# A change to a kernel

A Trainium2 kernel in Tile for eight cores. Each change is traced through the code before it is run; then its result is given, and at the end why.

## The inputs

From the reference program:

~~~python
kernel_name = 'mk_hybrid_d1_jaxref_r8_85cd35'
~~~

The reference program's inputs, by name, type and shape, before any split over the cores:

~~~text
L0_attn_a_x: bfloat16 [2, 2048, 128]
L0_attn_a_Wqkv: bfloat16 [384, 128]
L0_attn_a_Wproj: bfloat16 [128, 128]
L0_attn_a_bproj: bfloat16 [128]
L0_attn_b_W_pe: bfloat16 [8, 62]
L0_attn_b_b_pe: bfloat16 [62]
L0_attn_b_stt_energy: bfloat16 [1, 16, 1, 31]
L0_attn_b_W_fc: bfloat16 [128, 128]
L0_attn_b_gamma: bfloat16 [128]
L0_attn_b_beta: bfloat16 [128]
L0_ffn_ln_gamma: bfloat16 [128]
L0_ffn_ln_beta: bfloat16 [128]
L0_ffn_router_w: bfloat16 [8, 128]
L0_ffn_w12: bfloat16 [8, 1024, 128]
L0_ffn_w3: bfloat16 [8, 128, 512]
~~~

## The kernel

This version passes the check below. Parts that the changes do not touch are left out, as marked.

~~~python
from contextlib import ExitStack, contextmanager
import concourse.bass as bass
from concourse import mybir
from concourse.libnrt import PhysicalAddress, get_dma_mask_from_physical
from concourse.masks import make_identity
from concourse.replica_groups import logical_to_physical_core_id
BF = mybir.dt.bfloat16
F32 = mybir.dt.float32
I32 = mybir.dt.int32
U32 = mybir.dt.uint32
AF = mybir.ActivationFunctionType
ALU = mybir.AluOpType
AX = mybir.AxisListType
ET = mybir.EngineType
ALL = [list(range(8))]
NT = 4
# ... lines 17 to 23 left out
def kernel(tc, ins, outs):
    nc = tc.nc
    ins = {k: v[:] for k, v in ins.items()}
    V, S, G, T = nc.vector, nc.scalar, nc.gpsimd, nc.tensor
    def flat(ap):
        return ap.rearrange("p a b -> p (a b)")
    @contextmanager
    def after(*engines):
        with ExitStack() as st:
            for e in engines:
                prev = next((i for i in reversed(nc.cur_bb.bb.instructions) if i.engine == e), None)
                if prev is not None:
# ... lines 36 to 38 left out
    def ordered(*engines):
# ... lines 40 to 42 left out
        assert nc.cur_bb is bb
        traced = bb.bb.instructions
        start = next(k for k in reversed(range(len(traced))) if traced[k] is last) + 1
# ... lines 46 to 52 left out
    with (
        tc.sbuf_pool(name="const", bufs=1) as cp,
        tc.sbuf_pool(name="work", bufs=2) as wp,
        tc.sbuf_pool(name="one", bufs=1) as op,
        tc.tile_pool(name="dram", bufs=1, space=bass.MemoryType.DRAM) as dp,
        ExitStack() as psum,
    ):
        banks = [psum.enter_context(tc.psum_pool(name=f"bank{i}", bufs=1, reuse_waits="tile")) for i in range(8)]
        class Rot:
            def __init__(self, *idx):
                self.idx, self.k = idx, 0
            def tile(self, shape, dtype, name, tag=None):
                p = banks[self.idx[self.k % len(self.idx)]]
                self.k += 1
                return p.tile(shape, dtype, name=name, tag="bank")
# ... lines 68 to 81 left out
        eps = cp.tile([128, 3], F32, name="eps")
        for i, v in enumerate((1e-5, 1e-10, 1e-6)):
            V.memset(eps[:, i : i + 1], v)
# ... lines 85 to 88 left out
        G.affine_select(out=maskh[:], in_=maskh[:], pattern=[[-8, 16]], compare_op=ALU.is_ge, fill=0.0, base=0, channel_multiplier=1)
        G.affine_select(out=maskh[:], in_=maskh[:], pattern=[[8, 16]], compare_op=ALU.is_ge, fill=0.0, base=7, channel_multiplier=-1)
        mask8 = cp.tile([128, 16, 8], BF, name="mask8")
        G.tensor_copy(mask8[:], maskh[:].unsqueeze(2).broadcast_to([128, 16, 8]))
        pid = G.partition_id()
# ... lines 94 to 100 left out
        G.tensor_copy(q8[:], flat(i84[:]))
        pidf = cp.tile([128, 1], F32, name="pidf")
        G.tensor_copy(pidf[:], r8[:, bass.ds(pid, 1)])
        qf = cp.tile([128, 1], F32, name="qf")
        G.tensor_copy(qf[:], q8[:, bass.ds(pid, 1)])
        b4f = cp.tile([128, 1], F32, name="b4f")
        G.tensor_tensor(b4f[:], pidf[:], qf[:], ALU.subtract)
        b4e = cp.tile([128, 1], F32, name="b4e")
        G.tensor_scalar(b4e[:], b4f[:], 4.0, None, ALU.add)
# ... lines 110 to 113 left out
        G.tensor_tensor(sel_bt[:], sel_bt[:], ge4[:], ALU.mult)
        def stat_tiles(nm):
            return (
                op.tile([128, NT, 6], F32, name=nm + "st"),
                op.tile([128, NT, 2], F32, name=nm + "mv"),
                op.tile([128, NT], F32, name=nm + "rs"),
# ... lines 120 to 123 left out
        def rstd(s, mul, which, a=0, b=NT):
            S.activation(s[2][:, a:b], s[1][:, a:b, 1], AF.Abs_reciprocal_sqrt, bias=eps[:, which : which + 1], scale=mul)
        def preload(func, after):
            d = wp.tile([128, 1], F32, name="dummy")
            S.activation(d[:], after, func)
        def norm(out, xt, s, n, eng=None):
            (eng or V).tensor_scalar(out, xt, s[1][:, n, 0:1], s[2][:, n : n + 1], ALU.subtract, ALU.mult)
        def late_consts(c):
# ... lines 132 to 135 left out
            G.tensor_scalar(pm1f[:], pidf[:], -1.0, None, ALU.add)
            selp = c["selp"] = cp.tile([128, 2, 8], F32, name="selp")
            G.tensor_tensor(selp[:, 0], sel_lt[:], ge4[:], ALU.mult)
            G.tensor_scalar(selp[:, 1], r8[:], pm1f[:], None, ALU.is_lt)
            G.tensor_tensor(selp[:, 1], selp[:, 1], ge4[:], ALU.mult)
            c["par"] = par
            base_s = cp.tile([128, 1], F32, name="base_s")
            G.tensor_scalar(base_s[:], qf[:], 512.0, None, ALU.mult)
# ... lines 144 to 146 left out
            G.tensor_scalar(cntf[:], iu[:], base_s[:], None, ALU.add)
# ... lines 148 to 153 left out
            G.tensor_tensor(wblk[:], wpe_rep[:].unsqueeze(2).broadcast_to([128, 62, 16]), maskh[:].unsqueeze(1).broadcast_to([128, 62, 16]), ALU.mult)
            bpeh = cp.tile([1, 62], BF, name="bpeh")
            G.tensor_copy(bpeh[:, 31:62], bpe_row[:, 31:62])
            G.tensor_scalar(bpeh[:, 0:31], bpe_row[:, 0:31], 0.5, None, ALU.mult)
# ... lines 158 to 165 left out
            c["oall"] = op.tile([128, 8, 2, 256], BF, name="oall")
            c["cid"] = cp.tile([128, 544, 2], BF, name="cid")
            G.memset(c["cid"][:, 542:544, :], 0.0)
        def late_pieces(c):
            rcn = cp.tile([128, 5], F32, name="rcn")
            dg = c["dg"] = cp.tile([128, 5, 128], F32, name="dg")
            zer = cp.tile([128, 1024], BF, name="zer")
            def counts():
                V.reciprocal(rcn[:], c["cntf"][:])
                V.tensor_tensor(rcn[:, 0:1], rcn[:, 0:1], c["posm"][:], ALU.mult)
            def diag(*js):
                def f():
                    for j in js:
                        G.tensor_scalar(dg[:, j, :], identf[:], rcn[:, j : j + 1], None, ALU.mult)
                return f
            def zero():
                G.memset(zer[:], 0.0)
                nc.sync.dma_start(out=c["skew"][:].rearrange("n p c -> p n c"), in_=zer[:].unsqueeze(1).broadcast_to([128, NT, 1024]))
                nc.sync.dma_start(out=c["oall"][:].rearrange("p r a c -> p (r a c)").rearrange("p (u v) -> p u v", u=4), in_=zer[:].unsqueeze(1).broadcast_to([128, 4, 1024]))
            def one(i):
                return lambda: G.tensor_scalar(c["CW"][:, :, :, i, 8:9].rearrange("p a b c -> p (a b) c"), c["cwo"][:].unsqueeze(2), par[:, i : i + 1], None, ALU.mult)
            return {13: counts, 15: diag(0), 17: diag(1), 18: diag(2), 20: diag(3), 22: diag(4), 24: zero, 26: one(0), 28: one(1)}
# ... lines 188 to 196 left out
        with after(ET.SP):
# ... lines 198 to 200 left out
            nc.sync.dma_start(out=lngb_b[:, 0:1], in_=ins["L0_ffn_ln_gamma"].unsqueeze(1))
            nc.sync.dma_start(out=lngb_b[:, 1:2], in_=ins["L0_ffn_ln_beta"].unsqueeze(1))
            nc.sync.dma_start(out=bpe_row[:], in_=ins["L0_attn_b_b_pe"].unsqueeze(0))
            nc.sync.dma_start(out=flat(stt_hk[:]), in_=ins["L0_attn_b_stt_energy"].rearrange("a h b k -> (a b) (h k)").broadcast_to([128, 496]))
            nc.sync.dma_start(out=gb_bc[:, 0, :], in_=ins["L0_attn_b_gamma"].unsqueeze(0).broadcast_to([128, 128]))
            nc.sync.dma_start(out=gb_bc[:, 1, :], in_=ins["L0_attn_b_beta"].unsqueeze(0).broadcast_to([128, 128]))
        W12 = cp.tile([128, 8, 8, 128], BF, name="W12")
        W3 = cp.tile([128, 8, 4, 128], BF, name="W3")
        kve = op.tile([128, 8, 9], F32, name="kve")
        x1 = op.tile([128, NT, 128], F32, name="x1")
        s1 = stat_tiles("m1")
        C = {}
        identf = cp.tile([128, 128], F32, name="identf")
        lngb = cp.tile([128, 2], F32, name="lngb")
        ebase = cp.tile([128, 4], F32, name="ebase")
        onesf = cp.tile([128, 128], F32, name="onesf")
        tri_s = cp.tile([128, 128], BF, name="tri_s")
        tri = cp.tile([128, 128], BF, name="tri")
        sel_lt = cp.tile([128, 8], F32, name="sel_lt")
        wpe_rep = cp.tile([128, 62], BF, name="wpe_rep")
        wfcT = cp.tile([128, 128], BF, name="wfcT")
        rtT = cp.tile([128, 8], BF, name="rtT")
        par = cp.tile([128, 2], F32, name="par")
        alt = cp.tile([1, 2, 128], BF, name="alt")
        def pool_consts():
            make_identity(nc, identf[:])
            G.tensor_copy(lngb[:], lngb_b[:])
            G.memset(onesf[:], 1.0)
            G.memset(ebase[:], 2.718281828459045)
            G.affine_select(out=tri[:], in_=ones[:], pattern=[[1, 128]], compare_op=ALU.is_ge, fill=0.0, base=0, channel_multiplier=-1)
            G.affine_select(out=tri_s[:], in_=ones[:], pattern=[[1, 128]], compare_op=ALU.is_ge, fill=0.0, base=-1, channel_multiplier=-1)
            G.tensor_scalar(sel_lt[:], r8[:], pidf[:], None, ALU.is_lt)
        pp0, pp1, pj0, pj1, pt_ = Rot(0, 1), Rot(3, 4), Rot(2), Rot(5), Rot(6, 7)
        if True:
            wqT = cp.tile([128, 3, 128], BF, name="wqT")
            xn = op.tile([128, NT, 128], BF, name="xn")
            xnT = op.tile([128, 512], BF, name="xnT")
            phik = op.tile([128, NT, 128], BF, name="phik")
            vx = op.tile([128, NT, 129], BF, name="vx")
            phiq = op.tile([128, 512], BF, name="phiq")
            w12m = cp.tile([128, 8, 128], BF, name="w12m")
            w3m = cp.tile([128, 4, 128], BF, name="w3m")
            wprojT = cp.tile([128, 128], BF, name="wprojT")
            kvm = op.tile([128, 16, 8], F32, name="kvm")
            kvs = op.tile([128, 9], F32, name="kvs")
            sa = stat_tiles("a")
            def phi_act(ps):
                e = wp.tile([128, 512], BF, name="phie", bufs=3)[:, 0 : ps.shape[1]]
                S.activation(e, ps, AF.Exp)
                return e
            def phi_dve(out, ps, e):
                V.tensor_scalar(e, e, 1.0, None, ALU.min)
                V.scalar_tensor_tensor(out, ps, 0.0, e, ALU.max, ALU.add)
            with ordered(*STRICT):
                preload(AF.Abs_reciprocal_sqrt, eps[:, 0:1])
                pt = pt_.tile([128, 1024], BF, name="pt", tag="t")
                for j in range(3):
                    T.transpose(pt[:, 128 * j : 128 * j + 128], wq_raw[:, j, :], ident[:])
                S.copy(flat(wqT[:]), pt[:, 0:384])
                V.memset(vx[:, :, 128:129], 1.0)
                for n in range(NT):
                    V.bn_stats(sa[0][:, n, :], xb[:, n, :])
                for n in range(NT):
                    V.bn_aggr(sa[1][:, n, :], sa[0][:, n, :])
                rstd(sa, 1.0, 0)
                preload(AF.Exp, sa[2][:, 0:1])
                ptx = [pt_.tile([128, 1024], BF, name=f"ptx{i}", tag="t") for i in range(2)]
# ... lines 268 to 271 left out
                S.copy(xnT[:, 256:512], ptx[1][:, 0:256])
                kps = [p_.tile([128, 2, 128], F32, name=f"kps{i}", tag="p") for i, p_ in enumerate((pp0, pp1))]
                for n in range(NT):
                    T.matmul(kps[n // 2][:, n % 2, :], xnT[:, 128 * n : 128 * n + 128], wqT[:, 1, :], start=True, stop=True)
                vps = pp0.tile([128, 512], F32, name="vps", tag="p")
                for n in range(NT):
                    T.matmul(vps[:, 128 * n : 128 * n + 128], xnT[:, 128 * n : 128 * n + 128], wqT[:, 2, :], start=True, stop=True)
                ek = [phi_act(flat(kps[i][:])) for i in range(2)]
                S.copy(vx[:, :, 0:128], vps[:].rearrange("p (n c) -> p n c", n=NT))
                for i in range(2):
                    phi_dve(phik[:, 2 * i : 2 * i + 2, :].rearrange("p n c -> p (n c)"), flat(kps[i][:]), ek[i])
                pt12 = pt_.tile([128, 1024], BF, name="pt12", tag="t")
                for e in range(8):
                    T.transpose(pt12[:, 128 * e : 128 * e + 128], w12_raw[:, e, :], ident[:])
                S.copy(flat(w12m[:]), pt12[:])
                qps = pp1.tile([128, 512], F32, name="qps", tag="p")
                T.matmul(qps[:], wqT[:, 0, :], xnT[:], start=True, stop=True)
                kvps = pp0.tile([128, 129], F32, name="kvps", tag="p")
                for n in range(NT):
                    T.matmul(kvps[:], phik[:, n, :], vx[:, n, :], start=(n == 0), stop=(n == NT - 1))
                V.tensor_tensor(kvm[:], kvps[:, 0:128].rearrange("p (h m) -> p h m", m=8), mask8[:], ALU.mult)
                V.tensor_copy(kvs[:, 8:9], kvps[:, 128:129])
                V.tensor_reduce(kvs[:, 0:8], kvm[:].rearrange("p h m -> p m h"), AX.X, ALU.add)
                eq = phi_act(qps[:])
                phi_dve(phiq[:], qps[:], eq)
                pt3 = pt_.tile([128, 1024], BF, name="pt3", tag="t")
# ... lines 298 to 300 left out
                S.copy(flat(w3m[:]), pt3[:, 0:512])
                S.copy(wprojT[:], pt3[:, 512:640])
                preload(AF.Abs_reciprocal_sqrt, eps[:, 0:1])
                prj = [p_.tile([128, 2, 128], F32, name=f"prj{i}", tag="prj") for i, p_ in enumerate((pj0, pj1))]
                for n in range(NT):
                    T.matmul(prj[n // 2][:, n % 2, :], ident[:], xb[:, n, :], start=(n % 2 == 0), stop=False, skip_group_check=True)
                for n in range(NT):
                    T.matmul(prj[n // 2][:, n % 2, :], ones[0:1, :], bproj_row[:], start=False, stop=False, skip_group_check=True)
                ptw = pt_.tile([128, 1024], BF, name="ptw", tag="t")
# ... lines 310 to 314 left out
                wrp = pp1.tile([128, 64], F32, name="wrp", tag="p")
                T.matmul(wrp[:, 0:62], flat(rep8[:]), wpe8[:], start=True, stop=True)
                for i in range(2):
                    T.matmul(wrp[:, 62 + i : 63 + i], alt[:, i, :], ones[0:1, 0:1], start=True, stop=True)
                S.copy(wfcT[:], ptw[:, 0:128])
                S.copy(rtT[:], ptw[:, 128:136])
                S.activation(wpe_rep[:, 0:31], wrp[:, 0:31], AF.Copy, scale=0.5)
                S.copy(wpe_rep[:, 31:62], wrp[:, 31:62])
                S.copy(par[:], wrp[:, 62:64])
            with tc.collective(replica_groups=ALL, shared_outs=[W12[:], W3[:], kve[:]], sems=6) as cc:
                s = cc.sems
                def send12(i):
                    cc.remote_dma_broadcast_einops(W12[:, :, 2 * i : 2 * i + 2, :], w12m[:, 2 * i : 2 * i + 2, :], remote_sem=s[i], repeat="R p e f -> S p R e f")
                send12(0)
                cc.remote_dma_broadcast_einops(kve[:], kvs[:], remote_sem=s[5], repeat="R p f -> S p R f")
                cc.remote_dma_broadcast_einops(W3[:], w3m[:], remote_sem=s[4], repeat="R p e f -> S p R e f")
                for i in range(1, 4):
                    send12(i)
                cc.wait_inc(s[5], 16, acquire=[kve[:]])
                with after(ET.Pool):
                    pool_consts()
                    late_consts(C)
                for i in range(4):
                    cc.wait_inc(s[i], 16, acquire=[W12[:, :, 2 * i : 2 * i + 2, :]])
                cc.wait_inc(s[4], 16, acquire=[W3[:]])
            def warm(n):
                jk = pt_.tile([128, 1024], BF, name="jk", tag="t")
                for _ in range(n):
                    T.transpose(jk[:, 0:128], ident[:], ident[:])
            with ordered(*STRICT):
                kvt = op.tile([128, 8, 9], F32, name="kvt")
                V.tensor_tensor(kvt[:], kve[:], sel_bt[:].unsqueeze(2).broadcast_to([128, 8, 9]), ALU.mult)
                kvsum = op.tile([128, 9], F32, name="kvsum")
                V.tensor_reduce(kvsum[:], kvt[:].rearrange("p r f -> p f r"), AX.X, ALU.add)
                KS = op.tile([128, 128], BF, name="KS")
                V.tensor_scalar(KS[:], flat(mask8[:]), kvsum[:, 8:9], None, ALU.mult)
                warm(14)
                KV = op.tile([128, 16, 8], BF, name="KV")
                V.tensor_tensor(KV[:], kvsum[:, 0:8].unsqueeze(1).broadcast_to([128, 16, 8]), mask8[:], ALU.mult)
                attT = op.tile([128, 512], BF, name="attT")
                dn, oo = [], []
                for i in range(2):
                    d_ = (pp0, pp1)[i].tile([128, 256], F32, name=f"dn{i}", tag="p")
                    T.matmul(d_[:], KS[:], phiq[:, 256 * i : 256 * i + 256], start=True, stop=True)
                    dn.append(d_)
                for i in range(2):
                    o_ = (pp0, pp1)[i].tile([128, 256], F32, name=f"oo{i}", tag="p")
                    T.matmul(o_[:], flat(KV[:]), phiq[:, 256 * i : 256 * i + 256], start=True, stop=True)
                    oo.append(o_)
                warm(6)
                for i in range(2):
                    cs_ = slice(256 * i, 256 * i + 256)
                    dq = wp.tile([128, 256], F32, name="dq")
                    S.activation(dq[:], dn[i][:], AF.Square, bias=eps[:, 2:3])
                    S.activation(dq[:], dq[:], AF.Abs_reciprocal_sqrt)
                    V.tensor_tensor(attT[:, cs_], oo[i][:], dq[:], ALU.mult)
                    for n in (2 * i, 2 * i + 1):
                        T.matmul(prj[i][:, n % 2, :], attT[:, 128 * n : 128 * n + 128], wprojT[:], start=False, stop=True, skip_group_check=True)
                warm(14)
                for n in range(NT):
                    V.bn_stats(s1[0][:, n, :], prj[n // 2][:, n % 2, :])
                for n in range(NT):
                    V.bn_aggr(s1[1][:, n, :], s1[0][:, n, :])
                rstd(s1, 1.0 + 1e-5, 1)
                preload(AF.Silu, s1[2][:, 0:1])
                xh1 = op.tile([128, NT, 128], F32, name="xh")
                def x1_copy(i):
# ... lines 382 to 451 stand in the diff
                idx = op.tile([128, NT, 2], F32, name="idx")
                oh = op.tile([128, 2, NT, 8], F32, name="oh")
                mask = op.tile([128, NT, 8], BF, name="mask")
                posl = op.tile([128, NT + 1, 8], F32, name="posl")
                cev = op.tile([128, 8, 8], F32, name=nm + "cev")
                d2 = op.tile([128, NT], F32, name="d2")
                sm = op.tile([128, NT], F32, name="sm")
                p12 = op.tile([128, 2, NT], F32, name="p12")
                gw = op.tile([128, 2, NT, 8], F32, name="gw")
                cm = op.tile([128, 8, 8], F32, name="cm")
                pre = op.tile([128, 8], F32, name="pre")
                kept = op.tile([128, NT, 8], F32, name="kept")
                def r_low():
# ... lines 465 to 475 stand in the diff
                    for n in range(NT):
                        V.max_index(sri[:, n, :], srt[:, n, :], lgs[:, n, :])
                    G.tensor_copy(idx[:], sri[:, :, 0:2])
                def r_onehot():
                    V.tensor_tensor(
                        oh[:].rearrange("p k n e -> p n k e"),
                        r8[:].unsqueeze(1).unsqueeze(1).broadcast_to([128, NT, 2, 8]),
                        idx[:].unsqueeze(3).broadcast_to([128, NT, 2, 8]),
                        ALU.is_equal,
# ... lines 485 to 490 stand in the diff
                        G.tensor_scalar(sm[:], d2[:], 1.0, 1e-12, ALU.add, ALU.add)
                    for n in range(NT):
                        T.matmul(cps[:, NT, :], ones[:], mask[:, n, :], start=(n == 0), stop=(n == NT - 1))
                    for n in range(NT):
                        a, b = divmod(n, 2)
                        for m in range(2 * a):
                            T.matmul(cps[:, n, :], ones[:], mask[:, m, :], start=(m == 0), stop=False)
# ... lines 498 to 504 stand in the diff
                        cc.wait_inc(rsem, 16, acquire=[cev[:]])
                def r_gate():
                    V.reciprocal(p12[:, 0], sm[:])
                    G.tensor_tensor(p12[:, 1], d2[:], p12[:, 0], ALU.mult)
                    G.tensor_tensor(gw[:], oh[:], p12[:].unsqueeze(3).broadcast_to([128, 2, NT, 8]), ALU.mult)
                    G.tensor_tensor(gate[:], gw[:, 0], gw[:, 1], ALU.add)
                def r_prefix():
                    G.tensor_tensor(cm[:], cev[:], sel_lt[:].unsqueeze(2).broadcast_to([128, 8, 8]), ALU.mult)
                    V.tensor_reduce(pre[:], cm[:].rearrange("p r e -> p e r"), AX.X, ALU.add)
                    V.tensor_scalar(pre[:], pre[:], -1.0, CAP - 0.5, ALU.mult, ALU.add)
                def r_kept():
# ... lines 516 to 571 stand in the diff
        xh2 = op.tile([128, NT, 128], F32, name="xh2")
        dg = C["dg"]
        pg, pu, pt_, pm = Rot(0, 1), Rot(2, 3), Rot(4, 5), Rot(6, 7)
        with ordered(*STRICT):
            ipss = []
            for h_ in range(2):
                ips = pt_.tile([128, 512], F32, name="ips", tag="m")
                w_ = 512 if h_ == 0 else 128
                T.matmul(ips[:, 0:w_], onesf[:], dg[:].rearrange("p a b -> p (a b)")[:, 512 * h_ : 512 * h_ + w_], start=True, stop=True)
                ipss.append(ips)
            for h_ in range(2):
                w_ = 512 if h_ == 0 else 128
                S.copy(invc[:, 512 * h_ : 512 * h_ + w_], ipss[h_][:, 0:w_])
            preload(AF.Tanh, sb[2][:, 2:3])
            def warm(n):
                jk = pg.tile([128, 1024], BF, name="jk")
                for _ in range(n):
                    T.transpose(jk[:, 0:128], ident[:], ident[:])
            warm(8)
            ybh = op.tile([128, NT, 128], BF, name="ybh")
            ybl = op.tile([128, NT, 128], BF, name="ybl")
            yb = op.tile([128, NT, 128], F32, name="yb")
            x2b = op.tile([128, NT, 128], F32, name="x2b")
            cs = pm.tile([128, 512], F32, name="cs", tag="m")
            for n in range(NT):
                norm(ybh[:, n, :], x2[:, n, :], sb, n)
                a, b = divmod(n, 2)
                if n == 2:
                    for m in range(2):
                        T.matmul(cs[:, 256:512], ybh[:, m, :], ones[:].unsqueeze(1).broadcast_to([128, 2, 128]), start=(m == 0), stop=False)
# ... lines 602 to 606 left out
            with tc.collective(replica_groups=ALL, shared_outs=[te[:]], sems=1) as cc:
                (rsem,) = cc.sems
                cc.remote_dma_broadcast_einops(te[:], tail[:], remote_sem=rsem, repeat="R p f -> S p R f")
                with after(ET.Pool):
                    norm(yb[:, 0, :], x2[:, 0, :], sb, 0, G)
                cc.wait_inc(rsem, 16, acquire=[te[:]])
            gps, dpss, ths, ens = [], [], {}, {}
            def bias_mm(n):
                gp = pg.tile([128, 496], F32, name="gp", tag="g")
                dps = pu.tile([128, 496], F32, name="dps", tag="u")
                T.matmul(gp[:], ones[0:1, :], brow[:, 31:62, :].rearrange("p k h -> p (k h)"), start=True, stop=False)
                T.matmul(dps[:], ones[0:1, :], brow[:, 0:31, :].rearrange("p k h -> p (k h)"), start=True, stop=False)
                gps.append(gp)
                dpss.append(dps)
# ... lines 621 to 626 left out
            V.tensor_tensor(jp[:], te[:, :, 29].unsqueeze(1).broadcast_to([128, 2, 8]), selp[:], ALU.mult)
            V.tensor_reduce(pre2[:], jp[:], AX.X, ALU.add)
            for n in range(NT):
                V.scalar_tensor_tensor(ciT[:, 128 * n : 128 * n + 128], cs[:, 128 * n : 128 * n + 128], pre2[:, 0:1], invc[:, 30 + 128 * n : 158 + 128 * n], ALU.add, ALU.mult)
            vpid = V.partition_id()
            prev = (vpid + 7) % 8
            V.scalar_tensor_tensor(cih[:], te[:, bass.ds(prev, 1), :].rearrange("p a f -> p (a f)"), pre2[:, 1:2], invc[:, 0:30], ALU.add, ALU.mult)
            cidf = cid[:].rearrange("p u i -> p (u i)")
            def windows_pe(hb):
                pw = pt_.tile([128, 8, 128], BF, name="pw", tag="t")
# ... lines 637 to 640 left out
            def windows_act(hb, pw):
                pwv = pw[:].rearrange("p b (i q d) -> p b i q d", i=2, q=8)
                for i in range(2):
                    S.activation(CW[:, 8 * hb : 8 * hb + 8, :, i, 0:8], pwv[:, :, i], AF.Copy, scale=par[:, i : i + 1])
# ... lines 645 to 654 left out
            def e_tanh(n):
                ths[n] = wp.tile([128, 496], BF, name="th")
                S.activation(ths[n][:], gps[n][:], AF.Tanh, scale=0.5)
            def e_mul(n):
                ens[n] = wp.tile([128, 31, 16], BF, name="en", bufs=3)
                V.scalar_tensor_tensor(ens[n][:].rearrange("p k h -> p (k h)"), ths[n][:], 1.0, dpss[n][:], ALU.add, ALU.mult)
            def e_add(n, eng):
                eng.tensor_tensor(ens[n][:], ens[n][:], sttk[:], ALU.add)
            mxs = {}
            def e_max(n):
                mxs[n] = wp.tile([128, 16], BF, name="mx")
                V.tensor_reduce(mxs[n][:], ens[n][:].rearrange("p k h -> p h k"), AX.X, ALU.max)
            def e_sub(n):
                V.tensor_tensor(ens[n][:], ens[n][:], mxs[n][:].unsqueeze(1).broadcast_to([128, 31, 16]), ALU.subtract)
            def e_exp(n):
                we = wp.tile([128, 31, 16], BF, name="we")
                S.activation(we[:].rearrange("p k h -> p (k h)"), ens[n][:].rearrange("p k h -> p (k h)"), AF.Exp)
# ... lines 672 to 674 left out
            def e_read(n):
                Bt = wp.tile([128, 1024], BF, name="Bt", bufs=4)
                with after(ET.SP):
                    nc.sync.dma_start(out=Bt[:], in_=skew[n])
                Bts.append(Bt)
# ... lines 680 to 718 left out
            for n in range(1, NT):
                norm(yb[:, n, :], x2[:, n, :], sb, n, G)
            G.tensor_tensor(ybl[:], yb[:], ybh[:], ALU.subtract)
            G.tensor_tensor(x2b[:], x2[:], gb_bc[:, 1:2, :].broadcast_to([128, NT, 128]), ALU.add)
            fcs = []
            for a in (0, 2):
                fc = (pg if a == 0 else pu).tile([128, 2, 128], F32, name="fc", tag="g")
                for n in (a, a + 1):
                    T.matmul(fc[:, n - a, :], ident[:], ybh[:, n, :], start=(n == a), stop=False, skip_group_check=True)
                    T.matmul(fc[:, n - a, :], ident[:], ybl[:, n, :], start=False, stop=False, skip_group_check=True)
                    fcs.append(fc[:, n - a, :])
            pt_ = Rot(4, 1, 3, 5)
            ats, pos, ptcs = {}, {}, {}
            pair = lambda a: slice(a, a + 2)
            def c_trans(n):
                Bv = Bts[n][:].rearrange("p (j q) -> p q j", q=8)
                ats[n] = []
                for i in range(2):
                    pa = pt_.tile([128, 4, 128], BF, name="pa", tag="t")
                    for q in range(4):
                        T.transpose(pa[:, q, :], Bv[:, 4 * i + q, :], ident[:])
                    at = wp.tile([128, 4, 128], BF, name=f"at{i}", bufs=3)
                    if i == 0:
                        S.copy(at[:], pa[:])
                    else:
                        V.tensor_copy(at[:], pa[:])
                    ats[n].append(at)
            def c_conv(n):
                at = ats[n]
                pos[n] = po = pm.tile([128, 8, 2, 9], F32, name="po", tag="m")
                for q in range(8):
                    for b in range(4):
                        T.matmul(po[32 * b : 32 * b + 32, q].rearrange("p i m -> p (i m)"), at[q // 4][:, q % 4, 32 * b : 32 * b + 32], CW[:, 4 * n + b, q].rearrange("p i m -> p (i m)"), start=True, stop=True, tile_position=(0, 32 * b))
            def c_norm(n):
                po = pos[n]
                rc = wp.tile([128, 8, 2], F32, name="rc")
                V.reciprocal(rc[:], po[:, :, :, 8])
                V.tensor_tensor(cv[:, n, :].rearrange("p (i q d) -> p q i d", i=2, q=8), po[:, :, :, 0:8], rc[:].unsqueeze(3).broadcast_to([128, 8, 2, 8]), ALU.mult)
            def c_ft(n):
                ptcs[n] = pt_.tile([128, 1024], BF, name="ptc", tag="t")
                T.transpose(ptcs[n][:, 0:128], cv[:, n, :], ident[:])
                S.copy(cvT[:, 128 * n : 128 * n + 128], ptcs[n][:, 0:128])
            def c_fm(n):
                a, b = divmod(n, 2)
                T.matmul(fcs[n], cvT[:, 256 * a + b : 256 * a + 256 : 2], wfcT[:], start=False, stop=True, skip_group_check=True)
            def c_stat(a):
# ... lines 765 to 768 left out
                rstd(sc, 1.0, 2, a, a + 2)
            def c_vg(a):
                for n in (a, a + 1):
                    V.scalar_tensor_tensor(vg[:, n, :], fcs[n], sc[1][:, n, 0:1], gb_bc[:, 0, :], ALU.subtract, ALU.mult)
            def c_x3(a):
                for n in (a, a + 1):
                    V.scalar_tensor_tensor(x3[:, n, :], vg[:, n, :], sc[2][:, n : n + 1], x2b[:, n, :], ALU.mult, ALU.add)
            def c_x3s(a):
                for n in (a, a + 1):
                    V.bn_stats(s2[0][:, n, :], x3[:, n, :])
                for n in (a, a + 1):
                    V.bn_aggr(s2[1][:, n, :], s2[0][:, n, :])
                rstd(s2, 1.0 + 1e-5, 1, a, a + 2)
            nbs = op.tile([128, 2, NT], F32, name="nbs")
            def neg_shift(i, st, a):
                V.scalar_tensor_tensor(nbs[:, i, a : a + 2], st[1][:, a : a + 2, 0], -1.0, st[2][:, a : a + 2], ALU.mult, ALU.mult)
            def c_t_act(a):
                neg_shift(0, sc, a)
                tt = op.tile([128, 2, 128], F32, name="tt")
                for n in (a, a + 1):
                    S.activation(tt[:, n - a, :], fcs[n], AF.Identity, bias=nbs[:, 0, n : n + 1], scale=sc[2][:, n : n + 1])
                G.tensor_tensor(tt[:], tt[:], gb_bc[:, 0:1, :].broadcast_to([128, 2, 128]), ALU.mult)
                G.tensor_tensor(x3[:, a : a + 2, :], tt[:], x2b[:, a : a + 2, :], ALU.add)
            def c_xh_act(a):
                neg_shift(1, s2, a)
                for n in (a, a + 1):
                    S.activation(xh2[:, n, :], x3[:, n, :], AF.Identity, bias=nbs[:, 1, n : n + 1], scale=s2[2][:, n : n + 1])
            def c_xh(a):
                for n in (a, a + 1):
                    norm(xh2[:, n, :], x3[:, n, :], s2, n)
            c_trans(0)
            windows_act(1, pw1)
            preload(AF.Abs_reciprocal_sqrt, eps[:, 0:1])
            c_trans(1)
            c_conv(0)
            c_norm(0)
            c_trans(2)
            c_ft(0)
            c_conv(1)
            c_norm(1)
            c_trans(3)
            c_ft(1)
            c_conv(2)
            c_norm(2)
            c_fm(0)
            c_fm(1)
            c_conv(3)
            c_ft(2)
            c_norm(3)
            c_ft(3)
            c_stat(0)
            c_fm(2)
            c_fm(3)
            c_vg(0)
            c_x3(0)
            c_stat(2)
            c_x3s(0)
            c_vg(2)
# ... lines 827 to 841 stand in the diff
                node = arm.node_id_4
                def addr(r):
                    return PhysicalAddress.from_phys(logical_to_physical_core_id(base + r, node), node_id=node)
# ... lines 845 to 854 stand in the diff
~~~

## The check

Each version is built for the chip and then run in the instruction-level simulator with its race detector on. The run must end, and the outputs must be finite and agree with the reference within bounds. A version can fail by a data race, a semaphore race, a deadlock, NaN or inf, wrong values, a read of memory that it has not written, or a refusal by the build. The simulator fills memory that was never written with NaN and refuses most reads of bytes that still belong to an earlier tile. Tile gives a tile its slot at its first write; tiles of one tag take their slots in the order in which the code first writes them, while other ready work may be reordered; a deadlock over slots is found when the kernel is built. The race detector takes semaphore waits and drains, with what follows from them, as order. Queue order serves between TensorE's matmuls and transposes, except in the row-tile case below; on another engine it does not order a compute instruction's write after an earlier compute instruction's read, whatever the distance. It also counts as data races, when nothing orders them, two engines on one PSUM bank and 32-partition quadrant, reads included; two matmuls from different row tiles of one tiling mode into one bank and quadrant; and two Pool instructions in which different Q7 cores both read or both write the same 16 partitions, the cores being counted from each operand's start partition. A wait on an engine's compute instruction covers its earlier compute instructions. Most reads of SBUF or PSUM bytes last written under another tensor's name are refused, padding included.

## Change 1, to the kernel above

~~~diff
--- before.py
+++ after.py
@@ -382,70 +382,67 @@
                     S.copy(x1[:, 2 * i : 2 * i + 2, :], prj[i][:])
                 for n in range(NT):
                     norm(xh1[:, n, :], prj[n // 2][:, n % 2, :], s1, n)
-        def moe(xh, nm, xin, done, hook=None, first=None, act_half=1):
-            pg, pu, pm = Rot(0, 1, 2), Rot(3, 4, 5), Rot(6, 7)
+        def moe(xh, nm, xin, done, hook=None, extra=None, p1_at=2):
+            pg, pu, pm = Rot(0, 1), Rot(2, 3, 4), Rot(5, 6, 7)
+            items = [(e, c, a) for es in ((0, 1), (6, 7)) for a in range(2) for e in es for c in range(4)]
+            items[16:16] = [(e, c, None) for e in range(2, 6) for c in range(4)]
+            unit, at = 0.0, []
+            for it in items:
+                at.append(unit)
+                unit += 1.0 if it[2] is None else 0.5
+            cols = lambda a: slice(0, 512) if a is None else slice(256 * a, 256 * a + 256)
+            tiles = lambda a: range(NT) if a is None else range(2 * a, 2 * a + 2)
             with ordered(*STRICT):
-                ptf = [pm.tile([128, 256], F32, name=f"ptf{i}", tag="m") for i in range(2)]
-                for n in range(NT):
-                    T.transpose(ptf[n // 2][:, 128 * (n % 2) : 128 * (n % 2) + 128], xh[:, n, :], identf[:])
+                ptf = []
                 xT = op.tile([128, 512], BF, name="xT")
                 xTb = op.tile([128, 512], F32, name="xTb")
                 xlo = op.tile([128, 512], BF, name="xlo")
-                for i in range(2):
-                    half = slice(256 * i, 256 * i + 256)
-                    if i == act_half:
-                        S.activation(xT[:, half], ptf[i][:], AF.Identity, bias=lngb[:, 1:2], scale=lngb[:, 0:1])
+                def prep(i):
+                    p = pm.tile([128, 256], F32, name=f"ptf{i}", tag="m")
+                    ptf.append(p)
+                    for n in tiles(i):
+                        T.transpose(p[:, 128 * (n % 2) : 128 * (n % 2) + 128], xh[:, n, :], identf[:])
+                    if i == 0:
+                        S.activation(xT[:, cols(i)], p[:], AF.Identity, bias=lngb[:, 1:2], scale=lngb[:, 0:1])
                     else:
-                        V.tensor_scalar(xT[:, half], ptf[i][:], lngb[:, 0:1], lngb[:, 1:2], ALU.mult, ALU.add)
-                if act_half == 0:
-                    preload(AF.Silu, xT[:, 0:1])
-                if first is not None:
-                    for i in range(2):
-                        first(i)
-                for i in range(2):
-                    G.tensor_scalar(xTb[:, 256 * i : 256 * i + 256], xT[:, 256 * i : 256 * i + 256], lngb[:, 1:2], None, ALU.subtract)
+                        V.tensor_scalar(xT[:, cols(i)], p[:], lngb[:, 0:1], lngb[:, 1:2], ALU.mult, ALU.add)
+                    G.tensor_scalar(xTb[:, cols(i)], xT[:, cols(i)], lngb[:, 1:2], None, ALU.subtract)
+                prep(0)
                 hs, ys, finished = {}, {}, []
                 gate = op.tile([128, NT, 8], F32, name="gate")
                 acc = op.tile([128, NT, 128], F32, name=nm + "acc")
-                def ffn1(k):
-                    e, c = divmod(k, 4)
+                def ffn1(j):
+                    e, c, a = items[j]
+                    t = cols(a)
+                    w = t.stop - t.start
                     g = pg.tile([128, 512], F32, name="g", tag="g")
-                    T.matmul(g[:], W12[:, c, e, :], xT[:], start=True, stop=True)
+                    T.matmul(g[:, 0:w], W12[:, c, e, :], xT[:, t], start=True, stop=True)
                     sg = wp.tile([128, 512], BF, name="sg", bufs=4)
-                    S.activation(sg[:], g[:], AF.Silu)
+                    S.activation(sg[:, 0:w], g[:, 0:w], AF.Silu)
                     u = pu.tile([128, 512], F32, name="u", tag="u")
-                    T.matmul(u[:], W12[:, 4 + c, e, :], xT[:], start=True, stop=True)
-                    if k in (1, 3, 5, 7):
-                        ub = wp.tile([128, 512], BF, name="ub")
-                        S.copy(ub[:], u[:])
-                        u = ub
-                    hs[k] = (sg, u)
-                def hmul(k):
-                    sg, u = hs[k]
-                    h = wp.tile([128, 512], BF, name="h", bufs=9)
-                    V.tensor_tensor(h[:], sg[:], u[:], ALU.mult)
-                    hs[k] = h
-                def ffn2(k):
-                    e, c = divmod(k, 4)
-                    if c == 0:
+                    T.matmul(u[:, 0:w], W12[:, 4 + c, e, :], xT[:, t], start=True, stop=True)
+                    hs[j] = sg[:, 0:w], u[:, 0:w]
+                def hmul(j):
+                    sg, u = hs[j]
+                    h = wp.tile([128, 512], BF, name="h", bufs=10)[:, 0 : u.shape[1]]
+                    V.tensor_tensor(h, sg, u, ALU.mult)
+                    hs[j] = h
+                def ffn2(j):
+                    e, c, a = items[j]
+                    if e not in ys:
                         ys[e] = pm.tile([128, NT, 128], F32, name="y", tag="m")
-                    y = ys[e]
-                    h = hs.pop(k)
-                    for n in range(NT):
-                        T.matmul(y[:, n, :], h[:, 128 * n : 128 * n + 128], W3[:, :, c, 16 * e : 16 * e + 16], start=(c == 0 and n == 0), stop=(c == 3), skip_group_check=True)
-                    if c == 3:
-                        finished.append(e)
-                yws = {}
+                    h = hs.pop(j)
+                    for i, n in enumerate(tiles(a)):
+                        T.matmul(ys[e][:, n, :], h[:, 128 * i : 128 * i + 128], W3[:, :, c, 16 * e : 16 * e + 16], start=(c == 0 and n == 0), stop=(c == 3), skip_group_check=True)
+                    if c == 3 and (e > 5 or a != 0):
+                        finished.append((e, a))
                 def evacuate(e, i):
-                    y = ys[e]
-                    if i == 0:
-                        yws[e] = wp.tile([128, NT, 128], F32, name="yw", bufs=3)
-                    for n in (2 * i, 2 * i + 1):
-                        S.activation(yws[e][:, n, :], y[:, n, :], AF.Copy, scale=gate[:, n, e : e + 1])
-                    if i == 1:
-                        G.tensor_tensor(acc[:], yws[e][:], (xin if e == 0 else acc)[:], ALU.add)
-                lg = pm.tile([128, NT, 8], F32, name="lg", tag="m")
-                cps = pm.tile([128, NT + 1, 8], F32, name="cps", tag="m")
+                    yw = wp.tile([128, 2, 128], F32, name="yw", bufs=4)
+                    for n in tiles(i):
+                        S.activation(yw[:, n % 2, :], ys[e][:, n, :], AF.Copy, scale=gate[:, n, e : e + 1])
+                    ac = acc[:, 2 * i : 2 * i + 2, :]
+                    G.tensor_tensor(ac, yw[:], xin[:, 2 * i : 2 * i + 2, :] if e == 0 else ac, ALU.add)
+                rps = {}
                 lgs = op.tile([128, NT, 8], F32, name="lgs")
                 srt = op.tile([128, NT, 8], F32, name="srt")
                 sri = op.tile([128, NT, 8], U32, name="sri")
@@ -465,11 +462,12 @@
                     for i in range(2):
                         V.scalar_tensor_tensor(xlo[:, 256 * i : 256 * i + 256], ptf[i][:], lngb[:, 0:1], xTb[:, 256 * i : 256 * i + 256], ALU.mult, ALU.subtract)
                 def r_logits():
+                    lg = rps["lg"]
                     for n in range(NT):
                         T.matmul(lg[:, n, :], xT[:, 128 * n : 128 * n + 128], rtT[:], start=True, stop=False)
                         T.matmul(lg[:, n, :], xlo[:, 128 * n : 128 * n + 128], rtT[:], start=False, stop=True)
                 def r_max():
-                    V.tensor_scalar(lgs[:], lg[:], -1e4, 1e4, ALU.max, ALU.min)
+                    V.tensor_scalar(lgs[:], rps["lg"][:], -1e4, 1e4, ALU.max, ALU.min)
                     for n in range(NT):
                         V.max(srt[:, n, :], lgs[:, n, :])
                 def r_index():
@@ -485,6 +483,7 @@
                     )
                     G.tensor_tensor(mask[:], oh[:, 0], oh[:, 1], ALU.add)
                 def r_count():
+                    cps = rps["cps"]
                     with after(ET.Pool):
                         G.tensor_tensor(d2[:], srt[:, :, 1], srt[:, :, 0], ALU.subtract)
                         G.tensor_tensor(d2[:], ebase[:], d2[:], ALU.pow)
@@ -498,7 +497,7 @@
                         T.matmul(cps[:, n, :], (tri if b else tri_s)[:], mask[:, 2 * a, :], start=(a == 0), stop=False)
                         T.matmul(cps[:, n, :], tri_s[:], mask[:, 2 * a + 1, :], start=False, stop=True)
                 def r_exchange():
-                    V.tensor_copy(posl[:], cps[:])
+                    V.tensor_copy(posl[:], rps["cps"][:])
                     with tc.collective(replica_groups=ALL, shared_outs=[cev[:]], sems=1) as cc:
                         (rsem,) = cc.sems
                         cc.remote_dma_broadcast_einops(cev[:], posl[:, NT, :], remote_sem=rsem, repeat="R p f -> S p R f")
@@ -516,56 +515,69 @@
                     V.tensor_tensor(kept[:], posl[:, 0:NT, :], pre[:].unsqueeze(1).broadcast_to([128, NT, 8]), ALU.is_lt)
                     G.tensor_tensor(gate[:], gate[:], kept[:], ALU.mult)
                 steps = {1: [r_low], 2: [r_logits], 3: [r_max], 4: [r_index], 5: [r_onehot], 6: [r_count], 7: [r_exchange], 8: [r_gate], 9: [r_prefix], 10: [r_kept]}
-                todo, k2, freed = [], 0, {-2: 0, -1: 0}
-                for k in range(32 + 4):
-                    if k < 32:
-                        ffn1(k)
-                    for f in steps.get(k, []):
-                        f()
-                    if 1 <= k <= 32:
-                        hmul(k - 1)
+                hook = dict(hook or {})
+                todo, k2, freed = [], 0, {-3: 2, -2: 4, -1: 8}
+                N = len(items)
+                for j in range(N + 10):
+                    if j < N:
+                        k = at[j]
+                        ffn1(j)
+                        for f in (extra or {}).get(j, []):
+                            f()
+                        if j == p1_at:
+                            prep(1)
+                            rps["lg"] = pm.tile([128, NT, 8], F32, name="lg", tag="m")
+                            rps["cps"] = pm.tile([128, NT + 1, 8], F32, name="cps", tag="m")
+                    else:
+                        k = 32 + 0.5 * (j - N)
+                    for t in [t for t in steps if t <= k]:
+                        for f in steps.pop(t):
+                            f()
+                    if 1 <= j <= N:
+                        hmul(j - 1)
                     if k >= 11:
-                        todo += [(e, i) for e in finished if e < 6 for i in range(2)]
-                        finished[:] = [e for e in finished if e >= 6]
-                        if k >= 32 and 6 in finished:
-                            finished.remove(6)
-                            yw = wp.tile([128, NT, 128], F32, name="yw", bufs=3)
-                            for n in (2, 3):
-                                S.activation(yw[:, n, :], ys[6][:, n, :], AF.Copy, scale=gate[:, n, 6:7])
-                            G.tensor_tensor(acc[:, 2:4, :], yw[:, 2:4, :], acc[:, 2:4, :], ALU.add)
-                            for n in (0, 1):
-                                V.scalar_tensor_tensor(acc[:, n, :], ys[6][:, n, :], gate[:, n, 6:7], acc[:, n, :], ALU.mult, ALU.add)
+                        while finished:
+                            e, a = finished.pop(0)
+                            if e < 6:
+                                todo += [(e, 0), (e, 1)]
+                            elif e == 7:
+                                assert not todo
+                                done(a, ys[7], acc, gate)
+                            elif a == 0:
+                                todo.append((6, 0))
+                            else:
+                                for n in tiles(1):
+                                    V.scalar_tensor_tensor(acc[:, n, :], ys[6][:, n, :], gate[:, n, 6:7], acc[:, n, :], ALU.mult, ALU.add)
                         for _ in range(2 if k < 13 else 1):
                             if todo:
                                 e, i = todo.pop(0)
                                 evacuate(e, i)
-                                if i == 1:
-                                    freed[e] = k + 2
+                                if i == 1 or e == 6:
+                                    freed[e] = k + 1.5
                     n2 = 0
-                    while k2 <= min(31, k - (3 if k < 28 else 4)) and (k2 % 4 or freed.get(k2 // 4 - 2, 99) <= k) and (n2 < 2 or k > 29):
+                    lag = 3 if k < 24 else 2
+                    while k2 < min(N, j) and at[k2] <= k - lag and (items[k2][0] in ys or freed.get(items[k2][0] - 3, 99) <= k) and (n2 < 2 or k > 29):
                         ffn2(k2)
                         k2 += 1
                         n2 += 1
-                    if hook and k in hook:
+                    for t in [t for t in hook if t <= k]:
                         with after(ET.Pool, ET.SP):
-                            hook[k]()
-                assert k2 == 32, k2
-                done(ys[7], acc, gate)
+                            hook.pop(t)()
+                assert k2 == N and not finished and not todo, k2
         x2 = op.tile([128, NT, 128], F32, name="x2")
         sb = stat_tiles("b")
-        def done1(y, acc, gate):
-            preload(AF.Abs_reciprocal_sqrt, eps[:, 0:1])
-            def add(n):
+        def done1(a, y, acc, gate):
+            if a:
+                preload(AF.Abs_reciprocal_sqrt, eps[:, 0:1])
+            for n in (2 * a, 2 * a + 1):
                 V.scalar_tensor_tensor(x2[:, n, :], y[:, n, :], gate[:, n, 7:8], acc[:, n, :], ALU.mult, ALU.add)
-            def bn(n):
+            for n in (2 * a, 2 * a + 1):
                 V.bn_stats(sb[0][:, n, :], x2[:, n, :])
-            def ag(n):
+            for n in (2 * a, 2 * a + 1):
                 V.bn_aggr(sb[1][:, n, :], sb[0][:, n, :])
-            for f, n in ((add, 0), (add, 1), (bn, 0), (add, 2), (bn, 1), (ag, 0), (add, 3), (ag, 1), (bn, 2), (bn, 3), (ag, 2), (ag, 3)):
-                f(n)
-                if f is ag and n % 2:
-                    rstd(sb, 1.0, 0, n - 1, n + 1)
-        moe(xh1, "m1", x1, done1, late_pieces(C), x1_copy)
+            if a:
+                rstd(sb, 1.0, 0)
+        moe(xh1, "m1", x1, done1, late_pieces(C), {1: [lambda: x1_copy(0), lambda: x1_copy(1)]}, p1_at=0)
         x3 = op.tile([128, NT, 128], F32, name="x3")
         s2 = stat_tiles("m2")
         tri2, selp, invc, wblk, brow, sttk, _, CW, skew, cid = (C[k] for k in ("tri2", "selp", "invc", "wblk", "brow", "sttk", "par", "CW", "skew", "cid"))
@@ -827,15 +839,17 @@
             c_x3(2)
             c_xh_act(0)
             c_x3s(2)
+            preload(AF.Silu, s2[2][:, 2:3])
+        def finish1():
             c_xh(2)
         ob = op.tile([128, NT, 128], BF, name="ob")
-        def done2(y, acc, gate):
-            for n in range(NT):
+        def done2(a, y, acc, gate):
+            for n in (2 * a, 2 * a + 1):
                 V.scalar_tensor_tensor(ob[:, n, :], y[:, n, :], gate[:, n, 7:8], acc[:, n, :], ALU.mult, ALU.add)
-        moe(xh2, "m2", x3, done2, act_half=0)
+        moe(xh2, "m2", x3, done2, None, {0: [finish1]})
         oall = C["oall"]
         of = outs[0][:].rearrange("b (r a p e) c -> p (b r) a (e c)", r=4, a=2, e=2)
-        with tc.collective(replica_groups=ALL, shared_outs=[oall[:]], sems=2) as cc:
+        with tc.collective(replica_groups=ALL, shared_outs=[oall[:]], sems=4) as cc:
             for arm in tc.SwitchCoreId([ET.Pool]):
                 rank = arm.logical % 8
                 base = arm.logical - rank
@@ -845,10 +859,14 @@
                 def mask(r):
                     return get_dma_mask_from_physical(addr(r).phys, addr(0).phys)
                 root = addr(0)
-                for a in range(2):
-                    cc.remote_dma(oall[:, rank, a], ob[:, 2 * a : 2 * a + 2, :].rearrange("p b c -> p (b c)"), remote_sem=cc.sems[a], pid=root.pnc, routing_id=root.rid, dma_engine_mask=mask(rank))
+                for a in range(2 if rank else 0):
+                    cc.remote_dma(oall[:, rank, a], ob[:, 2 * a : 2 * a + 2, :].rearrange("p b c -> p (b c)"), remote_sem=cc.sems[2 * a + rank // 4], pid=root.pnc, routing_id=root.rid, dma_engine_mask=mask(rank))
                 if rank == 0:
+                    cc.wait_entry_barrier(synchronizes=[])
                     for a in range(2):
-                        cc.wait_inc(cc.sems[a], sum(mask(r).bit_count() for r in range(8)), acquire=[oall[:, :, a]])
+                        for ranks in (range(1, 4), range(4, 8)):
+                            cc.wait_inc(cc.sems[2 * a + ranks[0] // 4], sum(mask(r).bit_count() for r in ranks), acquire=[oall[:, ranks[0] : ranks[-1] + 1, a]])
         for a in range(2):
-            (nc.sync, nc.scalar)[a].dma_start(out=of[:, :, a], in_=oall[:, :, a])
+            (nc.sync, nc.sync)[a].dma_start(out=of[:, 0, a], in_=flat(ob[:, 2 * a : 2 * a + 2, :]))
+            for r0, r1 in ((1, 4), (4, 8)):
+                (nc.sync, nc.scalar)[a and r0 == 4].dma_start(out=of[:, r0:r1, a], in_=oall[:, r0:r1, a])
~~~

### Trace

1. Hunks in order.
   - `moe` signature: `first` becomes `extra`, and `p1_at` is new.
   - PSUM rotation: `pg` goes from banks 0,1,2 to 0,1; `pu` from 3,4,5 to 2,3,4; `pm` from 6,7 to 5,6,7.
   - `items` splits experts 0, 1, 6 and 7 into token halves. `prep(i)` makes `ptf`, `xT` and `xTb` by half.
   - `ffn1`/`hmul`/`ffn2` work on widths of 256 or 512; tag `h` has 10 buffers; `ub` is gone; `yw` becomes [128,2,128] with 4 buffers.
   - `lg` and `cps` are taken through `rps`.
   - The driver loop runs over j with the time k = `at[j]`; `done` is called per half.
   - First call: `x1_copy` moves to `extra` key 1, with `p1_at=0`. Second call: `finish1` at key 0.
   - Output: four semaphores; rank 0 no longer sends to itself; six output DMAs.

2. Items and times. Indices 0..15 are experts 0 and 1 in halves, with `at` 0..7.5; 16..31 are experts 2..5 in full, `at` 8..23; 32..47 are experts 6 and 7 in halves, `at` 24..31.5. N = 48. `items[16:16] = ...` inserts 16 entries after the first 16, so the count agrees.

3. Router steps: `r_low` at j=2 (k=1), `r_logits` at j=4, `r_max` at j=6, `r_count` at j=12, `r_exchange` at j=14, `r_kept` at j=18. In the first call `prep(1)` and the `rps` entries come at j=0; in the second at j=2, before the `steps` loop of the same trip. So `ptf[1]` exists when `r_low` reads it, and `rps["lg"]` before `r_logits`. This closes.

4. `pm` rotation in the first call: `ptf0` bank 5, `ptf1` bank 6, `lg` bank 7, `cps` bank 5, then y0 bank 6, y1 bank 7, y2 bank 5, y3 bank 6. Is each earlier holder done in code order? y0 is first written at j=6 (k=3), and `ptf1`'s last read is `r_low` at j=2. y1 begins at k>=5, after `r_max`. `cps` is first written at j=12, after `r_low`. y2 begins at k>=11, after `r_exchange`. These close. What held banks 5 and 2 before the call is a separate question.

5. Evacuation. From k=11 the halves of experts 0 and 1 go two per trip: `freed[0]` = 12.5 and `freed[1]` = 13.5. y3 starts with item 20 (`at` 12, so k>=15), later than 12.5. At the end, (6,0) and (7,0) finish four items apart, and `todo` is emptied between them, so `assert not todo` holds there.

6. Holders of banks 5 and 2 at entry to the first `moe`. `pj0, pj1` are `Rot(2)` and `Rot(5)`, and `prj = [p_.tile(...) ... enumerate((pj0, pj1))]`: prj[0] is bank 2, prj[1] is bank 5. Every bank pool has `bufs=1`, and every tile has `tag="bank"`, so the next tile of that bank needs the slot back. Its release depends on all accessors of the old tile.

7. Readers of prj: `bn_stats`, the four `norm(xh1...)` calls, and `S.copy(x1[:, 2 * i : 2 * i + 2, :], prj[i][:])` in `x1_copy`. The first two precede the call. `x1_copy` is only defined there and runs from `extra` at j=1: `{1: [lambda: x1_copy(0), lambda: x1_copy(1)]}`.

8. Before the change, did the same overlap exist? There `ptf` lay in banks 6 and 7, and `first(i)` copied x1 before any `ffn1`. Bank 2 was next used by `g` at k=2 and bank 5 by `u` at k=2, both after the copies. So the old order was sound.

9. After the change: `prep(0)` runs before the loop. Its `p = pm.tile(...)` is bank 5, and `T.transpose(p[...], xh[:, n, :], identf[:])` is its first write. That write needs prj[1] released, which needs `x1_copy(1)` on ScalarE. `x1_copy(1)` is issued at j=1, after `S.activation(xT[:, cols(i)], p[:], AF.Identity...)`, which reads that very `p`, and after the Silu of items 0 and 1, which read products of `xT`.

10. Could ScalarE run the copies early? They need only prj, so without an order they could go first. The body stands in `with ordered(*STRICT)`. The definition of STRICT and the chaining lines are left out. The code still points to ScalarE being in it: `preload(AF.Abs_reciprocal_sqrt, eps[:, 0:1])` in `done1` depends on nothing but a constant and would have no place to stay without a program order on ScalarE. With that order the cycle is: transpose into bank 5 waits for the release of prj[1]; the release waits for `x1_copy(1)`; that waits on ScalarE behind the Identity activation; the activation waits for the transpose.

11. A second cycle of the same kind lies on bank 2. `u` of item 0 is the first `pu` tile, bank 2, held by prj[0]. Its matmul waits for `x1_copy(0)`, which sits behind the Silu of item 1, whose `g` matmul follows the `u` matmul of item 0 in TensorE order. Both cycles come from the copies standing behind the banks' reuse.

12. Second call: `finish1` at key 0 writes xh2 for n = 2, 3 from `x3` in SBUF, before `prep(1)` at j=2 transposes them. It holds no PSUM tile. No cycle there.

13. Output: `oall` is written for ranks 1..7 by remote DMA and was zeroed by `zero` at hook 24. `of[:, 0, a]` is read from `ob`, written by `done2`. Semaphores are indexed `2 * a + rank // 4`, 0..3, matching `sems=4`; each wait sums the masks of exactly the ranks that send on it. Nothing fails earlier here.

14. Weighing: the slot cycle on bank 5 is met at the first instruction of the first `moe` and, given ScalarE in order, on every schedule. The build's slot allocation should find it before any simulation. The residual doubt is the unseen content of STRICT. The forecast is a deadlock over slots.

Verdict before the run: it deadlocks (chance of passing: 12 in 100).

### Result

The version deadlocked.

~~~text
concourse.bass_interp.DeadlockException: Deadlock detected!
Tile ptf0_494 (needed by I-495, InstMatmult from kernel.py::404) is waiting for a slot of tag 'bank' of pool 'bank5' (bufs=1); all of that tag's slots are held by prj1_318.
If the tiles on a line above must be live at the same time, raise bufs= for their tag or give some of them another tag.
Core 0, ins I-496, InstMatmult from kernel.py::404 deadlocked waiting for instruction I-495, InstMatmult from kernel.py::404 to start in instruction I-496
Core 0, ins I-497, InstActivation from kernel.py::406 deadlocked waiting for instruction I-495, InstMatmult from kernel.py::404 to complete in instruction I-497
Core 0, ins I-497, InstActivation from kernel.py::406 deadlocked waiting for instruction I-496, InstMatmult from kernel.py::404 to complete in instruction I-497
Core 0, ins I-498, InstTensorScalarPtr from kernel.py::409 deadlocked waiting for instruction I-497, InstActivation from kernel.py::406 to complete in instruction I-498
Core 0, ins I-517, InstMatmult from kernel.py::419 deadlocked waiting for instruction I-497, InstActivation from kernel.py::406 to complete in instruction I-517
Core 0, ins I-517, InstMatmult from kernel.py::419 deadlocked waiting for instruction I-496, InstMatmult from kernel.py::404 to start in instruction I-517
Core 0, ins I-519, InstActivation from kernel.py::421 deadlocked waiting for instruction I-517, InstMatmult from kernel.py::419 to complete in instruction I-519
Core 0, ins I-519, InstActivation from kernel.py::421 deadlocked waiting for instruction I-497, InstActivation from kernel.py::406 to start in instruction I-519
Core 0, ins I-521, InstMatmult from kernel.py::423 deadlocked waiting for instruction I-497, InstActivation from kernel.py::406 to complete in instruction I-521
Core 0, ins I-521, InstMatmult from kernel.py::423 deadlocked waiting for instruction I-517, InstMatmult 
~~~

## Trying a fix

Steps 9 and 10 found it: ptf0_494 is bank 5's tile, I-495 the first transpose in `prep(0)`, I-497 the Identity activation, and the holder prj1_318 awaits `x1_copy(1)`. The cut message omits step 11's bank 2. The rotations must reach both banks only after the deferred copies.

~~~diff
--- before.py
+++ after.py
@@ -384,5 +384,5 @@
                     norm(xh1[:, n, :], prj[n // 2][:, n % 2, :], s1, n)
         def moe(xh, nm, xin, done, hook=None, extra=None, p1_at=2):
-            pg, pu, pm = Rot(0, 1), Rot(2, 3, 4), Rot(5, 6, 7)
+            pg, pu, pm = Rot(0, 1), Rot(3, 4, 2), Rot(6, 7, 5)
             items = [(e, c, a) for es in ((0, 1), (6, 7)) for a in range(2) for e in es for c in range(4)]
             items[16:16] = [(e, c, None) for e in range(2, 6) for c in range(4)]
~~~

The copies stand at j=1. Bank 2 is now first written by `u` at j=2 and bank 5 by `lg` at j=4. Then cps takes bank 6, y0 bank 7, y1 bank 5 and y2 bank 6, each behind its holder's last read; the `freed` distance of three still fits. Bank counts and SBUF totals are unchanged. The doubt is a second fault in the other hunks, such as the unseen SBUF total or the output with its entry barrier. Chance of passing: 80 in 100.

The patched version passed the check.

The run confirms that starting `pu` at bank 3 and `pm` at bank 6 cures the fault for the check, though the patched version was not run on a chip. It keeps the copies at j=1 and each rotation's set of banks. The bank 2 half was not tested alone. "The rotations must reach both banks" later is too strong: issuing both copies before `prep(0)` would also break both cycles.

## Why change 1 failed

A tile's first write needs a free slot. The rule decides here because every bank pool has `bufs=1` and `Rot` gives every tile `tag="bank"`, so one tile with a reader still to come closes its whole bank. Before the change, ptf0 and ptf1 lay in banks 6 and 7, and `first(i)` ran ahead of every `ffn1`, so no tile of `moe` needed a bank of prj before the copies.

On a chip. The build stops while the instructions are being ordered, so no program exists and nothing reaches a chip.

The trace in hindsight. Steps 6, 7 and 9 decided it, and they hold. Step 10 rested on the left-out body of `ordered` and on STRICT, and its argument from `preload` was a guess. The message bears out the order on ScalarE: I-519, the Silu of item 0, waits for I-497 only to start. The second cycle, in step 11, is not named in the printed part of the message, and the patched version moves the first write of bank 2 behind the copies as well. The patched version turns the `pm` order of step 4 by one place: the bank names shift, while the distance of three tiles between holders and the times of step 5 stay.

To carry over. When a change reassigns PSUM banks or delays a reader of a tile from the phase before, list for each bank the old tile's last reader and the new tile's first writer, and check that the reader does not wait, by queue order or for data, on work that depends on that writer.
